# A change to a kernel

A Trainium2 kernel in raw Bass. Each change is traced through the code before it is run; then its result is given, and at the end why.

## The inputs

From the reference program:

~~~python
kernel_name = 'mk_recurrent_d2_jaxref_r8_718d5f'
~~~

The reference program's inputs, by name, type and shape:

~~~text
L0_attn_hidden_states: float32 [1, 1024, 256]
L0_attn_Wq: float32 [256, 2048]
L0_attn_bq: float32 [2048]
L0_attn_Wc: float32 [256, 1]
L0_attn_bc: float32 [1]
L0_attn_Wk: float32 [256, 128]
L0_attn_bk: float32 [128]
L0_attn_Wv: float32 [256, 128]
L0_attn_bv: float32 [128]
L0_attn_Wlk: float32 [256, 2048]
L0_attn_blk: float32 [2048]
L0_attn_Wlv: float32 [256, 2048]
L0_attn_blv: float32 [2048]
L0_attn_qn_w: float32 [128]
L0_attn_kn_w: float32 [128]
L0_attn_sink_k: float32 [16, 128]
L0_attn_sink_v: float32 [16, 128]
L0_attn_Wo: float32 [2048, 256]
L0_attn_bo: float32 [256]
L0_ffn_router_w: float32 [32, 256]
L0_ffn_gate_w: float32 [32, 96, 256]
L0_ffn_up_w: float32 [32, 96, 256]
L0_ffn_down_w: float32 [32, 256, 96]
L1_attn_Wq: float32 [2048, 256]
L1_attn_bq: float32 [2048]
L1_attn_Wk: float32 [512, 256]
L1_attn_bk: float32 [512]
L1_attn_Wv: float32 [512, 256]
L1_attn_bv: float32 [512]
L1_attn_Wo: float32 [256, 2048]
L1_attn_bo: float32 [256]
L1_attn_key_weights: float32 [32]
L1_ffn_weight: float32 [256, 256]
L1_ffn_lora_A: float32 [8, 16, 256]
L1_ffn_lora_B: float32 [8, 256, 16]
L1_ffn_router_w: float32 [8, 256]
~~~

## The kernel

This version passes the check below. Parts that the changes do not touch are left out, as marked.

~~~python
import numpy as np
import concourse.bass as bass
from concourse import mybir
from contextlib import ExitStack
F32 = mybir.dt.float32
BF16 = mybir.dt.bfloat16
FR = mybir.dt.float32r
I32 = mybir.dt.int32
U16 = mybir.dt.uint16
ALU = mybir.AluOpType
ACT = mybir.ActivationFunctionType
AX = mybir.AxisListType.X
P = 128
S = 1024
T = S // P
# ... lines 16 to 27 left out
G1, HPG, HD1 = 8, 4, 64
# ... lines 29 to 32 left out
def ge(eng, sem, value):
    if not isinstance(value, int) or value > 0:
        eng.wait_ge(sem, value)
class Link:
    def __init__(self, eng, sem, base=0):
        self.eng, self.sem, self.count, self.base = eng, sem, 0, base
# ... lines 39 to 57 left out
def build(nc, din, dout):
    with ExitStack() as ctx:
# ... lines 60 to 62 left out
        def sem(name):
            return ctx.enter_context(nc.semaphore(name))
# ... lines 65 to 105 left out
        PS = ctx.enter_context(nc.psum_tensor("PS", [P, 8, 512], F32))
# ... lines 107 to 111 left out
        def load(sp, dst, src):
            sp.dma_start(dst, src).then_inc(consts, 16)
            loads["n"] = loads.get("n", 0) + 1
        def layer_norm(tag, XN, with_loads):
# ... lines 116 to 120 left out
            with nc.Block() as block:
# ... lines 122 to 149 left out
                def _(dve):
# ... lines 151 to 161 left out
                    for t in range(T):
                        nc.vector.tensor_scalar(XN[:, t, :], X[:, t, :], MV[:, t, 0:1], SC[:, 1, t:t + 1],
                                                ALU.subtract, ALU.mult).then_inc(xn_ready, 1)
# ... lines 165 to 174 left out
                def _(act):
                    for t in range(T):
                        act.wait_ge(turned, t + 1)
                        nc.scalar.activation(XNT[:, :, t * P:(t + 1) * P],
                                             PS[:, t % 4, 0:D].rearrange("p (k n) -> p k n", k=KT),
                                             ACT.Copy).then_inc(copied, 1)
        def route(tag, LG, e0, E, K, compress):
# ... lines 182 to 208 left out
            with nc.Block() as block:
# ... lines 210 to 242 left out
                def _(act):
                    if compress:
                        act.wait_ge(c_max, 1)
                        nc.scalar.activation(MROW[0:1, 0:S], MROW[0:1, 0:S], ACT.Exp).then_inc(c_exp, 1)
# ... lines 247 to 249 left out
                    nc.scalar.activation(WT[0:E, :].rearrange("e (j n) -> e j n", j=2), PS[0:E, 1:3, :],
                                         ACT.Copy).then_inc(w_copied, 1)
# ... lines 252 to 265 left out
                def _(dve):
                    v = nc.vector
                    if compress:
# ... lines 269 to 272 left out
                        row = MROW[0:1, 0:S].rearrange("p (c r) -> p c r", r=RB)
# ... lines 274 to 277 left out
                        v.tensor_tensor(row, row, small.unsqueeze(2).to_broadcast([1, C0, RB]),
                                        ALU.subtract).then_inc(c_max, 1)
# ... lines 280 to 290 left out
                    v.tensor_tensor(buf(6), buf(0), each(T8[:, :, 0]), ALU.subtract).then_inc(shifted, 1)
# ... lines 292 to 294 left out
                    src, dst, step = 3, 4, 1
                    while step < E:
# ... lines 297 to 299 left out
                        src, dst, step = dst, src, 2 * step
# ... lines 301 to 342 left out
        MROW = BIG[:, 0:S + P + C0]
# ... lines 344 to 374 left out
        with nc.Block() as block:
            @block.sync
            def _(sp):
                def step(g, p):
                    ge(sp, h_used, UN * (g - 1))
                    sp.dma_start(WG[:, p], din["gate_t"][:, bass.ds(g * QKV, QKV)]
                                 .rearrange("(k p) n -> p k n", p=P)).then_inc(w_loaded[p], 16)
                    sp.dma_start(WU[:, p], din["up_t"][:, bass.ds(g * QKV, QKV)]
                                 .rearrange("(k p) n -> p k n", p=P)).then_inc(w_loaded[p], 16)
                    sp.dma_start(WD[:, p], din["down_t"][bass.ds(g * QKV, QKV), :]
                                 .rearrange("(c p) n -> p c n", p=P)).then_inc(w_loaded[p], 16)
                    for c, a, b, e in pieces:
                        sp.dma_start(WX[a:b, p, c, :],
                                     wt_dram[bass.ds(g * EG + e, 1), :].to_broadcast([b - a, S])
                                     ).then_inc(w_loaded[p], 16)
# ... lines 390 to 395 left out
            def _(pe):
                def down(v, p, c, n, first):
                    pe.wait_ge(h_ready, v + 1)
                    for j in range(4):
                        t = 4 * n + j
                        ins = nc.tensor.matmul(PS[:, t // 2, (t % 2) * D:(t % 2 + 1) * D],
                                               HU[:, n, j * P:(j + 1) * P], WD[:, p, c, :],
                                               start=(first and t % 2 == 0), stop=False, skip_group_check=True)
                    ins.then_inc(h_used, 1)
                def step(g, p):
                    pe.wait_ge(w_loaded[p], (g - p) * (8 * MOE_LOADS) + 16 * MOE_LOADS)
                    for c in range(CH):
                        for n in range(2):
                            v = g * UN + (2 * c + n)
                            s = (2 * c + n) % 2
                            for bank, w, used, done in ((4, WG, g_used, g_done), (5, WU, h_ready, u_done)):
                                ge(pe, used, v - 1)
                                for k in range(KT):
                                    ins = nc.tensor.matmul(PS[:, bank + 2 * s, :], w[:, p, k, c * P:(c + 1) * P],
                                                           XNT[:, k, n * 512:(n + 1) * 512],
                                                           start=(k == 0), stop=(k == KT - 1))
                                ins.then_inc(done, 1)
                            if c or n:
                                q = 2 * c + n - 1
                                down(v - 1, p, q // 2, q % 2, isinstance(g, int) and g == 0 and q < 2)
                            elif not (isinstance(g, int) and g == 0):
                                down(v - 1, 1 - p, CH - 1, 1, False)
# ... lines 423 to 429 left out
            def _(act):
                def step(g):
                    for q in range(UN):
                        v = g * UN + q
                        act.wait_ge(g_done, v + 1)
                        ge(act, h_ready, v - 1)
                        nc.scalar.activation(SG[:, q % 2, :], PS[:, 4 + 2 * (q % 2), :], ACT.Silu).then_inc(g_used, 1)
# ... lines 437 to 444 left out
            def _(dve):
                def step(g, p):
                    dve.wait_ge(w_loaded[p], (g - p) * (8 * MOE_LOADS) + 16 * MOE_LOADS)
                    for q in range(UN):
                        v = g * UN + q
                        c, n = q // 2, q % 2
                        dve.wait_ge(g_used, v + 1)
                        nc.vector.tensor_tensor(SG[:, q % 2, :], SG[:, q % 2, :],
                                                WX[:, p, c, n * 512:(n + 1) * 512], ALU.mult).then_inc(hu_link, 1)
                        dve.wait_ge(hu_link, v + 1)
                        dve.wait_ge(u_done, v + 1)
                        ge(dve, h_used, v - 1)
                        nc.vector.tensor_tensor(HU[:, q % 2, :], SG[:, q % 2, :], PS[:, 5 + 2 * (q % 2), :],
                                                ALU.mult).then_inc(h_ready, 1)
# ... lines 459 to 477 left out
        B_PJ, B_QK, B_S, B_PT, B_CTX = 0, 2, 3, 5, 6
# ... lines 479 to 481 left out
        with nc.Block() as block:
# ... lines 483 to 489 left out
            def _(dve):
# ... lines 491 to 496 left out
                for a in range(2):
                    v.tensor_tensor(C0T[:, :, a * HD0:(a + 1) * HD0], tcos,
                                    wn[:, a:a + 1, :].to_broadcast([P, T, HD0]), ALU.mult)
                    for b in range(2):
                        v.tensor_tensor(S0T[:, :, a * ROPE0 + 32 * b:a * ROPE0 + 32 * b + 32],
                                        tsin[:, :, 32 * b:32 * b + 32],
                                        wn[:, a:a + 1, 32 * (1 - b):32 * (1 - b) + 32].to_broadcast([P, T, 32]),
# ... lines 504 to 506 left out
        def real(h, n):
            return not isinstance(h, int) or 0 <= h < n
        with nc.Block() as block:
            @block.sync
            def _(sp):
                def step(h, p):
                    ge(sp, biased, T * (h - 1))
                    sp.dma_start(WR[:, p], din["w0"][:, bass.ds(h * QKV, QKV)]
                                 .rearrange("(k p) n -> p k n", p=P)).then_inc(wq_loaded[p], 16)
                    sp.dma_start(BR[:, p, :], din["b0"][bass.ds(h, 1), :].to_broadcast([P, QKV])
                                 ).then_inc(wq_loaded[p], 16)
# ... lines 518 to 523 left out
            def _(pe):
                def project(h, p, t):
                    if t == 0:
                        pe.wait_ge(wq_loaded[p], (h - p) * 16 + 32)
                    ge(pe, biased, T * h + t - 1)
                    for k in range(KT):
                        ins = nc.tensor.matmul(PS[:, B_PJ + t % 2, 0:QKV], XNT[:, k, t * P:(t + 1) * P],
                                               WR[:, p, k, :], start=(k == 0), stop=(k == KT - 1))
                    ins.then_inc(projected, 1)
                def turn(h, t):
                    pe.wait_ge(roped, 2 * h + (t // 4 + 1))
                    ge(pe, qkt_ready, T * h + t)
# ... lines 536 to 538 left out
                def scores(h, p, t):
                    b = B_S + t % 2
                    pe.wait_ge(qkt_ready, T * h + t + 1)
                    ge(pe, expd, T * h + t - 1)
# ... lines 543 to 550 left out
                def turn_p(h, t):
                    pe.wait_ge(p_ready, T * h + t + 1)
                    ge(pe, pt_ready, T * h + t)
# ... lines 554 to 557 left out
                def values(h, p, t):
# ... lines 559 to 561 left out
                    if t % 4 == 0:
                        ge(pe, ctx_copied, 2 * h + t // 4 - 1)
# ... lines 564 to 569 left out
                def step(i, p):
                    for t in range(T):
                        if real(i, H0):
                            project(i, p, t)
                        h, u = lagged(i, t, LAG_TURN)
                        if real(h, H0):
                            turn(h, u)
                        h, u = lagged(i, t, LAG_SCORES)
                        if real(h, H0):
                            scores(h, 1 - p if t >= LAG_SCORES else p, u)
                        h, u = lagged(i, t, LAG_TURN_P)
                        if real(h, H0):
                            turn_p(h, u)
                        h, u = lagged(i, t, LAG_VALUES)
                        if real(h, H0):
                            values(h, 1 - p if t >= LAG_VALUES else p, u)
# ... lines 586 to 593 left out
            def _(dve):
                v = nc.vector
                def bias(h, p, t):
                    if t == 0:
                        dve.wait_ge(wq_loaded[p], (h - p) * 16 + 32)
                    ge(dve, ctx_done, T * (h - 2) + min(t + 2, T))
                    dve.wait_ge(projected, T * h + t + 1)
                    v.tensor_tensor(RAW[:, p, t, :], PS[:, B_PJ + t % 2, 0:QKV], BR[:, p, :],
# ... lines 602 to 613 left out
                def rope(h, p, f):
                    n = 2 * h + f
                    dve.wait_ge(swapped, n + 1)
                    ge(dve, turned, T * (h - 1) + 4 * f + 4)
                    tt = slice(4 * f, 4 * f + 4)
# ... lines 619 to 630 left out
                def normalise(h, t):
                    s, u = t % 2, T * h + t
                    dve.wait_ge(expd, u + 1)
                    v.reciprocal(RS[:, s, :], LS[:, s, :]).then_inc(recip_link, 1)
# ... lines 635 to 641 left out
                def step(i, p):
                    for t in range(T):
                        h, u = lagged(i, t, LAG_SCORES + 1)
                        if real(h, H0):
                            normalise(h, u)
                        if real(i, H0):
                            bias(i, p, t)
                        if t == 0 and real(i - 1, H0):
                            rope(i - 1, 1 - p, 0)
                        if t == 4 and real(i - 1, H0):
                            rope(i - 1, 1 - p, 1)
                        h, u = lagged(i, t, LAG_SCORES)
                        if real(h, H0):
                            maxima(h, u)
                        h, u = lagged(i, t, LAG_VALUES + 1)
                        if u % 4 == 3 and real(h, H0):
                            copy_ctx(h, u // 4)
                        if t == 4 and real(i, H0):
                            square_sums(i, p, 0)
                        if t == 0 and real(i - 1, H0):
                            square_sums(i - 1, 1 - p, 1)
# ... lines 663 to 670 left out
            def _(act):
                def square(h, p, f):
                    n = 2 * h + f
                    act.wait_ge(biased, T * h + 4 * f + 4)
                    ge(act, roped, n)
                    tt = slice(4 * f, 4 * f + 4)
# ... lines 677 to 680 left out
                def copy_qk(h, t):
                    act.wait_ge(turned, T * h + t + 1)
                    nc.scalar.activation(QKT[:, :, t * P:(t + 1) * P],
                                         PS[:, B_QK, 0:256].rearrange("p (a n) -> p a n", a=2),
                                         ACT.Copy).then_inc(qkt_ready, 1)
                def exps(h, t):
                    s, u = t % 2, T * h + t
                    act.wait_ge(maxed, u + 1)
                    ge(act, p_turned, u - 1)
# ... lines 690 to 693 left out
                def copy_pt(h, t):
                    s, u = t % 2, T * h + t
                    act.wait_ge(p_turned, u + 1)
                    ge(act, ctx_done, u - 1)
                    lo = 0 if t else P
                    nc.scalar.activation(PT0[:, s, lo:2 * P], PS[:, B_PT, lo:2 * P], ACT.Copy)
                    nc.scalar.activation(PT0[0:C0 + 1, s, 2 * P:3 * P], PS[0:C0 + 1, B_PT, 2 * P:3 * P],
                                         ACT.Copy).then_inc(pt_ready, 1)
                def step(i, p):
                    for t in range(T):
                        h, u = lagged(i, t, LAG_TURN)
                        if real(h, H0):
                            copy_qk(h, u)
                        h, u = lagged(i, t, LAG_SCORES)
                        if real(h, H0):
                            exps(h, u)
                        h, u = lagged(i, t, LAG_TURN_P)
                        if real(h, H0):
                            copy_pt(h, u)
                        if t == 3 and real(i, H0):
                            square(i, p, 0)
                        if t == 7 and real(i, H0):
                            square(i, p, 1)
# ... lines 717 to 724 left out
            def _(pool):
                g = nc.gpsimd
                def scale(h, p, f):
                    n = 2 * h + f
                    link = Link(pool, nrm_link, n * (RSQRT_TENSOR_STEPS + 1))
                    tt = slice(4 * f, 4 * f + 4)
                    pool.wait_ge(summed, n + 1)
                    r = NRM[:, 2, f, :]
                    rsqrt_tensor_steps(g, link, r, NRM[:, 0, f, :], NRM[:, 1, f, :], NRM[:, 3, f, :], NC)
                    x = RAW[:, p, tt, 0:256].rearrange("p t (a d) -> p a t d", a=2)
                    for a in range(2):
                        ins = g.tensor_tensor(x[:, a], x[:, a], r.rearrange("p (a t) -> p a t", a=2)[:, a, :]
                                              .unsqueeze(2).to_broadcast([P, 4, HD0]), ALU.mult)
                    link(ins)
                    sw = TMP[:].rearrange("p a n -> p (a n)")[:, 0:512].rearrange("p (t a d) -> p t a d", t=4, a=2)
                    for a in range(2):
                        for b in range(2):
                            ins = g.tensor_tensor(sw[:, :, a, 32 * b:32 * b + 32],
                                                  x[:, a, :, 32 * (1 - b):32 * (1 - b) + 32],
                                                  S0T[:, tt, a * ROPE0 + 32 * b:a * ROPE0 + 32 * b + 32], ALU.mult)
                    ins.then_inc(swapped, 1)
                def sinks(h, p):
                    ge(pool, scored, T * (h - 1))
                    g.tensor_copy(CK[:, p, C0:C0 + 1], SKT[:, bass.ds(h, 1)]).then_inc(sink_k_set, 1)
                    pool.wait_ge(sink_k_set, h + 1)
                    ge(pool, ctx_done, T * (h - 1))
                    g.tensor_copy(CV[C0:C0 + 1, p, :], SVR[C0:C0 + 1, bass.ds(h * HD0, HD0)]).then_inc(sink_v_set, 1)
                    pool.wait_ge(sink_v_set, h + 1)
                def step(i, p):
                    if real(i - 1, H0):
                        scale(i - 1, 1 - p, 1)
                    if real(i, H0):
                        sinks(i, p)
                        scale(i, p, 0)
# ... lines 759 to 764 left out
        def output(tag, OT, WO, store):
# ... lines 766 to 768 left out
            with nc.Block() as block:
# ... lines 770 to 777 left out
                def _(pe):
                    for t in range(T):
                        ge(pe, used_o, t - 1)
# ... lines 781 to 806 left out
        W16 = BIG[:, 0:S].rearrange("p (j n) -> p j n", j=2)
        AXW = BIG[:, S:2 * S].rearrange("p (j n) -> p j n", j=2)
        with nc.Block() as block:
            @block.tensor
            def _(pe):
# ... lines 812 to 820 left out
                for t in range(T):
                    ge(pe, f_silu, t - 3)
# ... lines 823 to 828 left out
            def _(act):
                act.wait_ge(f_wide, 1)
                nc.scalar.activation(W16, PS[:, 0:2, :], ACT.Copy).then_inc(f_w, 1)
# ... lines 832 to 835 left out
            def _(dve):
                dve.wait_ge(f_w, 1)
                dve.wait_ge(f_ax, 1)
                for j in range(2):
                    nc.vector.scalar_tensor_tensor(out=AXW[:, j, :], in0=PS[:, 2 + j, :], scalar=SCALING1,
# ... lines 841 to 850 stand in the diff
        BR1 = sb1("BR1", [P, 2, QKV])
        KW = sb1("KW", [P, 2, HPG])
        KC = sb1("KC", [P, HPG])
        T1 = sb1("T1", [P, T, 2 * HD1])
        C1T, S1T = T1[:, :, 0:HD1], T1[:, :, HD1:2 * HD1]
        WO1A = sb1("WO1A", [P, NPAIR // 2, D])
        WO1B = XNT[:].rearrange("p k s -> p (k s)").rearrange("p (h n) -> p h n", n=D)
# ... lines 858 to 868 stand in the diff
        q_turned, q_upper, q_split = sem("q1_turned"), sem("q1_upper"), sem("q1_split")
# ... lines 870 to 876 stand in the diff
        NT = 4
        B_PJ, B_O, B_M, B_ST, B_T = 0, 1, 2, 4, 7
        PIECES = []
        for half in range(2):
            for j in range(NT * (half + 1)):
                first = max(half * 512, j * P)
                PIECES.append((half, j, first, (half + 1) * 512 - first,
                               PIECES[-1][4] + PIECES[-1][3] if PIECES else 0))
        NC1 = len(PIECES)
        M_PIECES = [(t, 0, (t + 1) * P, True) for t in range(NT)]
        for t in range(NT, T):
            M_PIECES += [(t, 512, (t - NT + 1) * P, True), (t, 0, 512, False)]
# ... lines 889 to 895 stand in the diff
        SLOT_Q = (10, 11)
        HEADS_Q, HEADS_M, HEADS_MT = 3, 2, 1
# ... lines 898 to 903 stand in the diff
            @block.sync
            def _(sp):
                sp.dma_start(C1T, din["cos1"].rearrange("(t p) d -> p t d", p=P)).then_inc(t1_loaded, 16)
                sp.dma_start(S1T, din["sin1"].rearrange("(t p) d -> p t d", p=P)).then_inc(t1_loaded, 16)
                def load_weights(g, p):
                    if not isinstance(g, int) or g >= 2:
                        sp.wait_ge(biased, T * (g - 1))
                    sp.dma_start(WR1[:, p], din["w1"][:, bass.ds(g * QKV, QKV)]
                                 .rearrange("(k p) n -> p k n", p=P)).then_inc(w1_loaded[p], 16)
                    sp.dma_start(BR1[:, p, :], din["b1"][bass.ds(g, 1), :].to_broadcast([P, QKV])
                                 ).then_inc(w1_loaded[p], 16)
                    sp.dma_start(KW[:, p, :], din["kw"][bass.ds(g, 1), :].to_broadcast([P, HPG])
                                 ).then_inc(w1_loaded[p], 16)
                def step(i, p):
                    for hh in range(HPG):
                        n = HPG * i + hh
                        if hh == 0 and real(i + 1, G1):
                            load_weights(i + 1, 1 - p)
# ... lines 922 to 929 stand in the diff
                sp.dma_start(WO1A[:], wo1[:, 0:NPAIR // 2, :]).then_inc(wo1_loaded, 16)
                with sp.Fori(1, G1 - 2, 2) as i:
                    step(i, 1)
                    step(i + 1, 0)
# ... lines 934 to 939 stand in the diff
                def scores(n, hh, p, c):
                    half, j, first, w, _at = PIECES[c]
                    bank = PS[:, B_ST + c % 3, 0:w]
                    if c == 0:
# ... lines 944 to 955 stand in the diff
                def maxima(n, hh, p, g, c):
                    t, first, w, last = M_PIECES[c]
                    if c == 0:
                        pe.wait_ge(q_split, 2 * n + 1)
                        if hh == 0:
                            pe.wait_ge(k_split, 2 * g + 2)
                    if c == NT:
                        pe.wait_ge(q_split, 2 * n + 2)
                    ge(pe, m_reduced, NC1 * n + c - 1)
                    bank = PS[:, B_M + c % 2, 0:w]
                    ins = nc.tensor.matmul(bank, QH[0:HD1, hh, t * P:(t + 1) * P],
                                           KH[0:HD1, p, first:first + w], start=True, stop=not last)
                    if last:
                        ins = nc.tensor.matmul(bank[:, w - P:w], IDB[:], MASK1[:], start=False, stop=True)
                    ins.then_inc(m_scored, 1)
                def turn_maxima(n, s):
                    pe.wait_ge(m_ready, n + 1)
                    ge(pe, q_split, at_most(2 * (n + HEADS_Q - HEADS_MT - 1) + 1, 2 * NHEAD))
                    nc.tensor.transpose(PS[0:T, B_T, 0:P], MN[:, s, :], ID[:]).then_inc(m_turned, 1)
                def values(n, p, c):
# ... lines 976 to 984 stand in the diff
                def project(g, p, t):
                    if t == 0:
                        pe.wait_ge(w1_scaled, g + 1)
                        ge(pe, q_split, 2 * (HPG * (g - 1) + PJ_HH + HEADS_Q))
                    ge(pe, biased, T * g + t)
                    for k in range(KT):
                        ins = nc.tensor.matmul(PS[:, B_PJ, 0:QKV], XNT[:, k, t * P:(t + 1) * P],
                                               WR1[:, p, k, :], start=(k == 0), stop=(k == KT - 1))
                    ins.then_inc(projected, 1)
                def turn_k(g, b):
                    pe.wait_ge(roped, T * g + NT * (b + 1))
                    if b == 0:
                        ge(pe, m_copied, HPG * (g - 1) + PJ_HH + HEADS_MT + 1)
                    else:
                        pe.wait_ge(biased, T * g + T)
                    for t in range(NT * b, NT * b + NT):
                        ins = nc.tensor.transpose(PS[:, B_PJ if b else B_T, (t % NT) * P:(t % NT + 1) * P],
                                                  ROT1[:, t, NQ - HD1:NQ + HD1], ID[:])
                    ins.then_inc(k_turned, 1)
                def turn_q(h, g, n, slot, b, hh):
                    if b == 0 and hh != PJ_HH:
                        ge(pe, m_copied, n + HEADS_MT + 1)
                    if b == 1:
                        ge(pe, q_split, 2 * h)
                    if hh == PJ_HH:
                        pe.wait_ge(k_split, 2 * g + 1 + b)
                    for t in range(NT * b, NT * b + NT):
                        ins = nc.tensor.transpose(PS[:, B_PJ if b else B_T, (t % NT) * P:(t % NT + 1) * P],
                                                  ROT1[:, t, slot * HD1:(slot + 2) * HD1], ID[:])
                    ins.then_inc(q_turned, 1)
                def step(i, p):
                    for hh in range(HPG):
                        n = HPG * i + hh
                        for c in range(NC1):
                            if real(n, NHEAD):
                                scores(n, hh, p, c)
                            h, k, s, g = head_at(i, p, hh, HEADS_M)
                            if real(h, NHEAD):
                                maxima(h, k, s, g, c)
                            h, k, s, g = head_at(i, p, hh, HEADS_MT)
                            if c == SLOT_MT and real(h, NHEAD):
                                turn_maxima(h, k % 2)
                            h, k, s, g = head_at(i, p, hh, -1)
                            for piece in VALUES_LATE:
                                if c == 0 and real(h, NHEAD):
                                    values(h, s, piece)
                            for piece in VALUES.get(c, []):
                                if real(n, NHEAD):
                                    values(n, p, piece)
                            if hh == PJ_HH and real(i + 1, G1):
                                if c < T:
                                    project(i + 1, 1 - p, c)
                                if c in SLOT_K:
                                    turn_k(i + 1, SLOT_K.index(c))
                            h, k, s, g = head_at(i, p, hh, HEADS_Q)
                            if c in SLOT_Q and real(h, NHEAD):
                                turn_q(h, g, n, k, SLOT_Q.index(c), hh)
                for i in (-1, 0):
                    step(i, i % 2)
                with pe.Fori(1, G1 - 2, 2) as i:
                    step(i, 1)
                    step(i + 1, 0)
                step(G1 - 1, 1)
                step(G1, 0)
            @block.vector
            def _(dve):
                v = nc.vector
                def reduce_maxima(n, s, c):
                    t, _first, w, last = M_PIECES[c]
                    if c == 0:
                        ge(dve, m_turned, n - 1)
                    dve.wait_ge(m_scored, NC1 * n + c + 1)
                    dst = MN[:, s, t:t + 1] if t < NT or not last else MN2[:, s, t - NT:t - NT + 1]
                    v.tensor_reduce(dst, PS[:, B_M + c % 2, 0:w], AX, ALU.max, negate=True).then_inc(m_reduced, 1)
# ... lines 1059 to 1061 left out
                def bias(g, p, t):
                    if t == 0:
                        ge(dve, o_done, 2 * HPG * (g - 1))
                    ge(dve, roped, T * g + t - SWAPS + 1)
                    dve.wait_ge(projected, T * g + t + 1)
                    v.tensor_tensor(V1[:, p, t, 0:HD1], PS[:, B_PJ, NQ + HD1:QKV], BR1[:, p, NQ + HD1:QKV], ALU.add)
                    v.tensor_tensor(RAW1[:, t % SWAPS, :], PS[:, B_PJ, 0:NQ + HD1], BR1[:, p, 0:NQ + HD1],
                                    ALU.add).then_inc(biased, 1)
                def rope(g, t):
                    n = T * g + t
                    if t == 0:
                        ge(dve, q_turned, 2 * HPG * g)
                        ge(dve, k_turned, 2 * g)
                    dve.wait_ge(biased, n + 1)
                    dve.wait_ge(swapped, n + 1)
                    v.tensor_tensor(ROT1[:, t, :].rearrange("p (h d) -> p h d", d=HD1),
                                    RAW1[:, t % SWAPS, :].rearrange("p (h d) -> p h d", d=HD1),
                                    C1T[:, t:t + 1, :].to_broadcast([P, HPG + 1, HD1]), ALU.mult).then_inc(rope_link, 1)
                    dve.wait_ge(rope_link, n + 1)
# ... lines 1081 to 1102 stand in the diff
                        for c in range(NC1):
                            h, k, s, g = head_at(i, p, hh, HEADS_M)
                            if real(h, NHEAD):
                                reduce_maxima(h, k % 2, c)
                            h, k, s, g = head_at(i, p, hh, HEADS_Q - 1)
# ... lines 1108 to 1117 stand in the diff
                                if ROPE_LAG <= c < T + ROPE_LAG:
                                    rope(i + 1, c - ROPE_LAG)
                                for b in range(2):
                                    if c == SLOT_K[b] + 1:
                                        lower_k(i + 1, 1 - p, b)
                            h, k, s, g = head_at(i, p, hh, HEADS_Q)
                            if c == NC1 - 1 and real(h, NHEAD):
# ... lines 1125 to 1133 stand in the diff
                with dve.Fori(1, G1 - 2, 2) as i:
                    step(i, 1)
                    step(i + 1, 0)
                step(G1 - 1, 1)
                step(G1, 0)
            @block.scalar
            def _(act):
                def exps(n, c):
                    half, _j, _first, w, at = PIECES[c]
                    if c in (0, NT):
                        ge(act, o_done, 2 * n - 1 + half)
                    act.wait_ge(scored, NC1 * n + c + 1)
                    nc.scalar.activation(PT[:, at:at + w], PS[:, B_ST + c % 3, 0:w], ACT.Exp).then_inc(expd, 1)
                def copy_maxima(h, s):
# ... lines 1148 to 1163 stand in the diff
                        for c in range(NC1):
                            if real(n, NHEAD):
                                exps(n, c)
# ... lines 1167 to 1172 stand in the diff
                            if c in SLOT_Q and real(h, NHEAD):
                                upper_q(h, k, SLOT_Q.index(c))
                for i in (-1, 0):
                    step(i, i % 2)
                with act.Fori(1, G1 - 2, 2) as i:
# ... lines 1178 to 1183 stand in the diff
                def scale_weights(g, p):
                    pool.wait_ge(w1_loaded[p], (g - p) * 24 + 48)
                    g_.tensor_tensor(KW[:, p, :], KW[:, p, :], KC[:], ALU.mult).then_inc(w1_link, 1)
                    pool.wait_ge(w1_link, g + 1)
                    for cols in [WR1[:, p, k, 0:NQ] for k in range(KT)] + [BR1[:, p, 0:NQ]]:
                        x = cols.rearrange("p (h d) -> p h d", d=HD1)
                        ins = g_.tensor_tensor(x, x, KW[:, p, :].unsqueeze(2).to_broadcast([P, HPG, HD1]), ALU.mult)
                    ins.then_inc(w1_scaled, 1)
                def swap(g, t):
                    n = T * g + t
                    pool.wait_ge(biased, n + 1)
                    ge(pool, roped, n - 1)
                    x = RAW1[:, t % SWAPS, :].rearrange("p (h d) -> p h d", d=HD1)
                    y = TMP[:, t % 2, 0:NQ + HD1].rearrange("p (h d) -> p h d", d=HD1)
                    for b in range(2):
                        ins = g_.tensor_tensor(y[:, :, 32 * b:32 * b + 32], x[:, :, 32 * (1 - b):32 * (1 - b) + 32],
                                               S1T[:, t:t + 1, 32 * b:32 * b + 32].to_broadcast([P, HPG + 1, 32]),
                                               ALU.mult)
                    ins.then_inc(swapped, 1)
                def step(g, p):
                    scale_weights(g, p)
                    for t in range(T):
                        swap(g, t)
                pool.wait_ge(ones_set, 1)
# ... lines 1208 to 1210 left out
                with pool.Fori(2, G1 - 1, 2) as g:
                    step(g, 0)
                    step(g + 1, 1)
        output("out1", OT1, [WO1A[:, c, :] for c in range(NPAIR // 2)] + [WO1B[:, c, :] for c in range(NPAIR // 2)],
               True)
def rope_tables(pos, half, rest, dim):
    inv = (np.float32(1.0) / np.power(np.float32(10000.0), np.arange(half, dtype=np.float32) * np.float32(2.0)
# ... lines 1218 to 1223 left out
def layouts(a):
# ... lines 1225 to 1242 left out
    q = a["L1_attn_Wq"].reshape(G1, HPG * HD1, D)
    k, v = (a[f"L1_attn_W{n}"].reshape(G1, HD1, D) for n in "kv")
    out["w1"] = c(np.concatenate([q, k, v], 1).reshape(G1 * QKV, D).T)
    out["b1"] = c(np.concatenate([a["L1_attn_bq"].reshape(G1, HPG * HD1), a["L1_attn_bk"].reshape(G1, HD1),
                                  a["L1_attn_bv"].reshape(G1, HD1)], 1))
    out["wo1"], out["bo1"] = c(a["L1_attn_Wo"].T), c(a["L1_attn_bo"])
    out["kw"] = c(a["L1_attn_key_weights"].reshape(G1, HPG))
# ... lines 1250 to 1265 left out
    out["cos0"], out["sin0"] = rope_tables(np.arange(S), ROPE0 // 2, HD0 - ROPE0, ROPE0)
    out["cos_e"], out["sin_e"] = rope_tables(ends, ROPE0 // 2, HD0 - ROPE0, ROPE0)
    out["cos1"], out["sin1"] = rope_tables(np.arange(S), HD1 // 2, 0, HD1)
    return out
def kernel(**inputs):
# ... lines 1271 to 1276 left out
    for name, a in layouts({k: _np.asarray(v) for k, v in inputs.items()}).items():
        arrays[f"in_{name}"] = a
        din[name] = nc.dram_tensor(f"in_{name}", a.shape, _mybir.dt.from_np(a.dtype), kind="ExternalInput").ap()
    out = nc.dram_tensor("out", (S, D), F32, kind="ExternalOutput").ap()
    build(nc, din, out)
    r = _run(nc, [arrays], core_ids=[0])
    return r.results[0]["out"].reshape(1, S, D)
~~~

## The check

Each version is built for the chip and then run in the instruction-level simulator with its race detector on. The run must end, and the outputs must be finite and agree with the reference within bounds. A version can fail by a data race, a semaphore race, a deadlock, NaN or inf, wrong values, a read of memory that it has not written, or a refusal by the build. The simulator fills memory that was never written with NaN and refuses most reads of bytes that still belong to an earlier tile.

## Change 1, to the kernel above

~~~diff
--- before.py
+++ after.py
@@ -841,10 +841,12 @@
                                                    in1=W16[:, j, :], op0=ALU.mult, op1=ALU.mult).then_inc(f_axw, 1)
         layer1_ffn.close()
         sb1 = allocator(ctx)
-        QH, QL = sb1("QH", [HD1 + 1, HPG, S], FR), sb1("QL", [HD1 + 1, HPG, S], FR)
-        KH, KL = sb1("KH", [HD1 + 1, 2, S], FR), sb1("KL", [HD1 + 1, 2, S], FR)
+        QH = sb1("QH", [P, HPG, S], FR)
+        QL = sb1("QL", [HD1 + 1, HPG, S], FR)
+        KHL = sb1("KHL", [P, 2, S], FR)
+        KH = sb1("KH", [HD1 + 1, 2, S], FR)
         PT = sb1("PT", [P, 36 * P])
-        V1 = sb1("V1", [P, 2, T, P])
+        V1 = sb1("V1", [P, 2, T, HD1 + 1])
         RAW1 = sb1("RAW1", [P, 3, QKV - HD1])
         ROT1 = sb1("ROT1", [P, T, QKV - HD1])
         WR1 = sb1("WR1", [P, 2, KT, QKV])
@@ -858,11 +860,13 @@
         MN = sb1("MN", [P, 2, T])
         MN2 = sb1("MN2", [P, 2, T // 2])
         MT = sb1("MT", [T, 2, P], FR)
-        RS1 = sb1("RS1", [HD1, 512])
+        recip_dram = nc.dram_tensor("reciprocals", (1, S), F32, kind="Internal").ap()
+        ROWS = sb1("ROWS", [P, S])
+        SR = sb1("SR", [P, 2, S // P])
         w1_loaded = [sem("w1_loaded_even"), sem("w1_loaded_odd")]
         t1_loaded, wo1_loaded, w1_scaled, w1_link = (sem("t1_loaded"), sem("wo1_loaded"), sem("w1_scaled"),
                                                      sem("w1_scale_link"))
-        ones_set = sem("ones_set")
+        ones_set, o_scaled = sem("ones_set"), sem("o1_scaled")
         projected, biased, swapped = sem("projected1"), sem("biased1"), sem("swapped1")
         rope_link, roped = sem("rope1_link"), sem("roped1")
         k_turned, k_upper, k_split = sem("k1_turned"), sem("k1_upper"), sem("k1_split")
@@ -870,7 +874,9 @@
         m_scored, m_reduced, m_ready = sem("m1_scored"), sem("m1_reduced"), sem("m1_ready")
         m_turned, m_copied, m_loaded = sem("m1_turned"), sem("m1_copied"), sem("m1_loaded")
         scored, expd = sem("scored1"), sem("expd1")
-        o_done, recip_done, o_scaled = sem("o1_done"), sem("recip1_done"), sem("o1_scaled")
+        o_done, o_copied, sum_copied = sem("o1_done"), sem("o1_copied"), sem("sum1_copied")
+        sum_spread, recip_done, recip_stored, recip_loaded = (sem("sum1_spread"), sem("recip1_done"), sem("recip1_row"),
+                                                           sem("recip1_loaded"))
         OT1 = BIG[:].rearrange("p (c s) -> p c s", c=NPAIR)
         NQ = HPG * HD1
         NHEAD = G1 * HPG
@@ -889,7 +895,8 @@
         SLOT_MT = 0
         VALUES = {2: [0], 3: [1], 4: [2], 5: [3], 7: [4, 5], 8: [6], 9: [7], 10: [8], 11: [9]}
         VALUES_LATE = [10, 11]
-        SLOT_SCALE = (6, 1)
+        SLOT_COPY = (6, 1)
+        SLOT_RECIP, SLOT_SCALE = 4, 10
         PJ_HH = 1
         ROPE_LAG = 2
         SLOT_K = (8, 10)
@@ -898,6 +905,8 @@
         SWAPS = 3
         def head_at(i, p, hh, ahead):
             return HPG * i + hh + ahead, (hh + ahead) % HPG, (p + (hh + ahead) // HPG) % 2, i + (hh + ahead) // HPG
+        def sum_row(hh):
+            return slice(HD1, HD1 + 1) if hh % 2 == 0 else slice(HD1 + 32, HD1 + 33)
         def at_most(count, limit):
             return min(count, limit) if isinstance(count, int) else count
         with nc.Block() as block:
@@ -922,8 +931,21 @@
                         h, slot, _s, _g = head_at(i, p, hh, HEADS_MT)
                         if real(h, NHEAD):
                             sp.wait_ge(m_copied, h + 1)
-                            sp.dma_start(QH[HD1:HD1 + 1, slot, :].bitcast(F32),
+                            sp.dma_start(QL[HD1:HD1 + 1, slot, :].bitcast(F32),
                                          MT[0:T, slot % 2, :].bitcast(F32)).then_inc(m_loaded, 16)
+                        h, slot, _s, _g = head_at(i, p, hh, -1)
+                        if real(h, NHEAD):
+                            row = ROWS[sum_row(slot)]
+                            sp.wait_ge(sum_copied, 2 * h + 2)
+                            sp.dma_start(SR[:, 0, :], row).then_inc(sum_spread, 16)
+                            sp.wait_ge(recip_done, h + 1)
+                            ge(sp, recip_loaded, 16 * h)
+                            sp.dma_start(recip_dram.rearrange("o (p c) -> (o p) c", p=P), SR[:, 1, :]
+                                         ).then_inc(recip_stored, 16)
+                            sp.wait_ge(recip_stored, 16 * h + 16)
+                            ge(sp, o_scaled, h)
+                            sp.dma_start(ROWS[0:HD1, :], recip_dram.to_broadcast([HD1, S])
+                                         ).then_inc(recip_loaded, 16)
                 for i in (-1, 0):
                     step(i, i % 2)
                 wo1 = din["wo1"].rearrange("(h p) n -> p h n", p=P)
@@ -934,6 +956,7 @@
                 sp.wait_ge(biased, T * G1)
                 sp.dma_start(WO1B, wo1[:, NPAIR // 2:NPAIR, :]).then_inc(wo1_loaded, 16)
                 step(G1 - 1, 1)
+                step(G1, 0)
                 sp.wait_ge(wo1_loaded, 32)
             @block.tensor
             def _(pe):
@@ -944,12 +967,11 @@
                         pe.wait_ge(m_loaded, 16 * (n + 1))
                         pe.wait_ge(ones_set, 1)
                     ge(pe, expd, NC1 * n + c - 2)
-                    kh, kl = KH[:, p, j * P:(j + 1) * P], KL[:, p, j * P:(j + 1) * P]
-                    qh, ql = QH[:, hh, first:first + w], QL[:, hh, first:first + w]
                     own = j * P >= half * 512
-                    nc.tensor.matmul(bank, kh, qh, start=True, stop=False)
-                    nc.tensor.matmul(bank, kl, qh, start=False, stop=False)
-                    ins = nc.tensor.matmul(bank, kh, ql, start=False, stop=not own)
+                    nc.tensor.matmul(bank, KHL[:, p, j * P:(j + 1) * P], QH[:, hh, first:first + w],
+                                     start=True, stop=False)
+                    ins = nc.tensor.matmul(bank, KH[:, p, j * P:(j + 1) * P], QL[:, hh, first:first + w],
+                                           start=False, stop=not own)
                     if own:
                         ins = nc.tensor.matmul(bank[:, 0:P], MASK1[:], IDB[:], start=False, stop=True)
                     ins.then_inc(scored, 1)
@@ -976,9 +998,9 @@
                     half, j, first, w, at = PIECES[c]
                     pe.wait_ge(expd, NC1 * n + c + 1)
                     if j == 0:
-                        ge(pe, o_scaled, 2 * n + half)
+                        ge(pe, o_copied, 2 * n + half)
                     end = j == NT * (half + 1) - 1
-                    ins = nc.tensor.matmul(PS[:, B_O, first - half * 512:512], V1[:, p, j, :], PT[:, at:at + w],
+                    ins = nc.tensor.matmul(PS[0:HD1 + 1, B_O, first - half * 512:512], V1[:, p, j, :], PT[:, at:at + w],
                                            start=(j == 0), stop=end)
                     if end:
                         ins.then_inc(o_done, 1)
@@ -1081,22 +1103,30 @@
                     v.tensor_tensor(ROT1[:, t, :], ROT1[:, t, :], TMP[:, t % 2, 0:NQ + HD1], ALU.add)\
                         .then_inc(roped, 1)
                 def lower_k(g, p, b):
-                    dve.wait_ge(k_upper, 2 * g + b + 1)
+                    dve.wait_ge(k_upper, 4 * g + 2 * b + 2)
                     dst = slice(b * 512, b * 512 + 512)
-                    v.tensor_tensor(KL[0:HD1, p, dst], PS[HD1:P, B_PJ if b else B_T, :], KH[0:HD1, p, dst].bitcast(F32),
-                                    ALU.subtract).then_inc(k_split, 1)
+                    v.tensor_tensor(KHL[HD1:P, p, dst], PS[HD1:P, B_PJ if b else B_T, :],
+                                    KH[0:HD1, p, dst].bitcast(F32), ALU.subtract).then_inc(k_split, 1)
                 def lower_q(h, slot, b):
-                    dve.wait_ge(q_upper, 2 * h + b + 1)
+                    dve.wait_ge(q_upper, 4 * h + 2 * b + 2)
                     dst = slice(b * 512, b * 512 + 512)
                     v.tensor_tensor(QL[0:HD1, slot, dst], PS[0:HD1, B_PJ if b else B_T, :],
                                     QH[0:HD1, slot, dst].bitcast(F32), ALU.subtract).then_inc(q_split, 1)
-                def scale(n, pair, hh, half):
+                def rows_of(pair, hh, cols):
+                    return OT1[HD1 * (hh % 2):HD1 * (hh % 2) + HD1, bass.ds(pair, 1), cols]
+                def copy_outputs(n, pair, hh, half):
                     dve.wait_ge(o_done, 2 * n + half + 1)
-                    v.reciprocal(RS1[:], PS[HD1:P, B_O, :]).then_inc(recip_done, 1)
-                    dve.wait_ge(recip_done, 2 * n + half + 1)
-                    v.tensor_tensor(OT1[HD1 * (hh % 2):HD1 * (hh % 2) + HD1, bass.ds(pair, 1),
-                                        half * 512:half * 512 + 512],
-                                    PS[0:HD1, B_O, :].unsqueeze(1), RS1[:].unsqueeze(1), ALU.mult).then_inc(o_scaled, 1)
+                    v.tensor_scalar(rows_of(pair, hh, slice(half * 512, half * 512 + 512)),
+                                    PS[0:HD1, B_O, :].unsqueeze(1), 1.0, None, ALU.mult).then_inc(o_copied, 1)
+                def reciprocals(n):
+                    dve.wait_ge(sum_spread, 16 * n + 16)
+                    ge(dve, recip_stored, 16 * n)
+                    v.reciprocal(SR[:, 1, :], SR[:, 0, :]).then_inc(recip_done, 1)
+                def scale(n, pair, hh):
+                    dve.wait_ge(o_copied, 2 * n + 2)
+                    dve.wait_ge(recip_loaded, 16 * n + 16)
+                    v.tensor_tensor(rows_of(pair, hh, slice(0, S)), rows_of(pair, hh, slice(0, S)),
+                                    ROWS[0:HD1, :].unsqueeze(1), ALU.mult).then_inc(o_scaled, 1)
                 def step(i, p):
                     for hh in range(HPG):
                         n = HPG * i + hh
@@ -1108,10 +1138,16 @@
                             if c == 0 and real(h, NHEAD):
                                 lower_q(h, k, 1)
                             h, k, s, g = head_at(i, p, hh, -1)
-                            if c == SLOT_SCALE[1] and real(h, NHEAD):
-                                scale(h, HPG // 2 * i + (hh - 1) // 2, k, 1)
-                            if c == SLOT_SCALE[0] and real(n, NHEAD):
-                                scale(n, HPG // 2 * i + hh // 2, hh, 0)
+                            pair = HPG // 2 * i + (hh - 1) // 2
+                            if real(h, NHEAD):
+                                if c == SLOT_COPY[1]:
+                                    copy_outputs(h, pair, k, 1)
+                                if c == SLOT_RECIP:
+                                    reciprocals(h)
+                                if c == SLOT_SCALE:
+                                    scale(h, pair, k)
+                            if c == SLOT_COPY[0] and real(n, NHEAD):
+                                copy_outputs(n, HPG // 2 * i + hh // 2, hh, 0)
                             if hh == PJ_HH and real(i + 1, G1):
                                 if c < T:
                                     bias(i + 1, 1 - p, c)
@@ -1125,9 +1161,7 @@
                                 lower_q(h, k, 0)
                 v.memset(KC[:], float(HD1) ** -0.5)
                 v.memset(KH[HD1:HD1 + 1, :, :].bitcast(F32), 1.0)
-                v.memset(KL[HD1:HD1 + 1, :, :].bitcast(F32), 0.0)
-                v.memset(QL[HD1:HD1 + 1, :, :].bitcast(F32), 0.0)
-                v.memset(V1[:, :, :, HD1:P], 1.0).then_inc(ones_set, 1)
+                v.memset(V1[:, :, :, HD1:HD1 + 1], 1.0).then_inc(ones_set, 1)
                 dve.wait_ge(t1_loaded, 32)
                 for i in (-1, 0):
                     step(i, i % 2)
@@ -1148,16 +1182,23 @@
                     act.wait_ge(m_turned, h + 1)
                     ge(act, m_loaded, 16 * (h - 1))
                     nc.scalar.activation(MT[:, s, :], PS[0:T, B_T, 0:P], ACT.Copy).then_inc(m_copied, 1)
+                def copy_sums(n, hh, half):
+                    act.wait_ge(o_copied, 2 * n + half + 1)
+                    ge(act, sum_spread, 16 * (n - 1))
+                    nc.scalar.activation(ROWS[sum_row(hh), half * 512:half * 512 + 512], PS[HD1:HD1 + 1, B_O, :],
+                                         ACT.Copy).then_inc(sum_copied, 1)
                 def upper_k(g, p, b):
                     ge(act, scored, NC1 * HPG * (g - 1))
                     act.wait_ge(k_turned, 2 * g + b + 1)
-                    nc.scalar.activation(KH[0:HD1, p, b * 512:b * 512 + 512], PS[HD1:P, B_PJ if b else B_T, :],
-                                         ACT.Copy).then_inc(k_upper, 1)
+                    dst, bank = slice(b * 512, b * 512 + 512), B_PJ if b else B_T
+                    nc.scalar.activation(KHL[0:HD1, p, dst], PS[HD1:P, bank, :], ACT.Copy).then_inc(k_upper, 1)
+                    nc.scalar.activation(KH[0:HD1, p, dst], PS[HD1:P, bank, :], ACT.Copy).then_inc(k_upper, 1)
                 def upper_q(h, slot, b):
                     ge(act, scored, NC1 * (h - HPG + 1))
                     act.wait_ge(q_turned, 2 * h + b + 1)
-                    nc.scalar.activation(QH[0:HD1, slot, b * 512:b * 512 + 512], PS[0:HD1, B_PJ if b else B_T, :],
-                                         ACT.Copy).then_inc(q_upper, 1)
+                    for rows in (slice(0, HD1), slice(HD1, P)):
+                        nc.scalar.activation(QH[rows, slot, b * 512:b * 512 + 512], PS[0:HD1, B_PJ if b else B_T, :],
+                                             ACT.Copy).then_inc(q_upper, 1)
                 def step(i, p):
                     for hh in range(HPG):
                         n = HPG * i + hh
@@ -1167,6 +1208,11 @@
                             h, k, s, g = head_at(i, p, hh, HEADS_MT)
                             if c == SLOT_MT and real(h, NHEAD):
                                 copy_maxima(h, k % 2)
+                            h, k, s, g = head_at(i, p, hh, -1)
+                            if c == SLOT_COPY[1] and real(h, NHEAD):
+                                copy_sums(h, k, 1)
+                            if c == SLOT_COPY[0] and real(n, NHEAD):
+                                copy_sums(n, hh, 0)
                             if hh == PJ_HH and c in SLOT_K and real(i + 1, G1):
                                 upper_k(i + 1, 1 - p, SLOT_K.index(c))
                             h, k, s, g = head_at(i, p, hh, HEADS_Q)
@@ -1178,6 +1224,7 @@
                     step(i, 1)
                     step(i + 1, 0)
                 step(G1 - 1, 1)
+                step(G1, 0)
             @block.gpsimd
             def _(pool):
                 g_ = nc.gpsimd
~~~

### Trace

1. The diff in order.
   - Buffers: QH grows to 128 partitions. KL is replaced by KHL [128, 2, S], KH keeps 65 rows, V1 shrinks to 65 columns.
   - RS1 goes. `recip_dram`, ROWS and SR come.
   - Semaphores: new `o_copied`, `sum_copied`, `sum_spread`, `recip_stored`, `recip_loaded`; `recip_done` and `o_scaled` change their counting.
   - Slots: `SLOT_COPY = (6, 1)`, `SLOT_RECIP = 4`, `SLOT_SCALE = 10`; helper `sum_row`.
   - SP: the maxima row goes to QL row 64; a chain ROWS -> SR -> DRAM -> ROWS[0:64] is added, with `step(G1, 0)`.
   - PE: `scores` uses two products instead of three; `values` waits on `o_copied` and writes PS[0:65, B_O].
   - DVE: new thresholds in `lower_k` and `lower_q`; `scale` is split into `copy_outputs`, `reciprocals`, `scale`; two memsets are removed.
   - ACT: new `copy_sums` reads PS[64:65, B_O]; `upper_k` and `upper_q` issue two copies each; `step(G1, 0)` is added.

2. Space. Per partition QH, QL, KHL and KH cost what QH, QL, KH, KL did. V1 falls from 2*8*128*4 = 8192 to 2*8*65*4 = 4160 bytes. RS1 gives back 2048; ROWS and SR cost 4096 + 64. The total falls by 1920 bytes.

3. Does the two-product score keep the value? KHL rows 0-63 hold the upper k and rows 64-127 the lower; QH holds the upper q in both halves. The first matmul therefore gives kh*qh + kl*qh. The second, KH (row 64 = 1.0) with QL (row 64 = the negated maxima), gives kh*ql minus the maximum. The algebra matches the old three products.

4. Who writes the new rows? QH rows 64-127: the second trip of `for rows in (slice(0, HD1), slice(HD1, P))`. KHL[64:128]: `lower_k`. QL row 64: the DMA with `m_loaded`, on which `scores` waits, so the removed QL memset leaves nothing unwritten. KH row 64 and V1 column 64 keep memsets before `ones_set`.

5. Split thresholds. Each (h, b) now adds 2 to `q_upper`. For h=0: b=0 waits 2, b=1 waits 4. For h=31, b=1: 4*31+4 = 128 = 2*2*32. `k_upper` goes likewise, to 4*7+4 = 32. Each wait covers both copies. Overwriting is held by `ge(act, scored, ...)`, which covers all scores of the slot's previous user. `maxima` waits on `q_split` and `k_split`, two heads before `scores` reads. This closes.

6. Operand legality. `lower_k` takes one PSUM input, one SBUF input; `copy_outputs` takes one PSUM input; `scale` reads two SBUF inputs, OT1 at partition 0 or 64 and ROWS at 0. For odd heads the quadrants differ. The Trainium skill's VectorE page says such an instruction can hang with a later one that shares a quadrant of its second read, if no wait, explicit DRAIN or held instruction stands between; ROWS starts in quadrant 0. The same page says that the compiler back end refuses differing starts for `tensor_tensor`. The old `scale` had one PSUM input, so this is new. Does the check used here see it? The check builds the kernel and simulates it; whether that build applies this refusal is not shown in the printed lines. The existing `lower_q` has only one SBUF input and settles nothing. This stays an open risk; the removal of RS1 does not decide it.

7. The DRAM chain. For head h SP waits `sum_copied` 2h+2, spreads to SR[:,0], waits `recip_done` h+1, stores, waits `recip_stored` 16h+16, waits `o_scaled` h, then loads ROWS[0:64]. DVE waits `sum_spread` 16h+16 before the reciprocal and `recip_loaded` 16h+16 before `scale`. One DMA per semaphore is in flight. SR[:,0] is rewritten only after `recip_done`; the sum rows alternate 64 / 96, and `ge(act, sum_spread, 16 * (n - 1))` covers head n-2's reader. This closes.

8. Deadlock? At head step n SP first serves `m_copied` for n+1, produced by ACT at c=0. The chain for n-1 then needs ACT at c=1 and DVE at c=4, and for `o_scaled` DVE at c=10 of the step before. From SP, PE's `scores` of n+1 waits directly only for the load already issued. For the last head, h=31 is served in `step(8, 0)` at hh=0, now run on SP and ACT as well as PE and DVE. No cycle appears.

9. Bank B_O = 1. Its readers are now two: DVE in `copy_outputs` (PS[0:64]) and ACT in `copy_sums` (PS[64:65]). ACT starts with `act.wait_ge(o_copied, 2 * n + half + 1)`, so DVE and ACT do not meet on the same half. What holds the next writer back? `values` has `ge(pe, o_copied, 2 * n + half)` at j == 0, then a `start=True` matmul into PS[0:65, B_O, ...], row 64 included. Nothing there names `sum_copied`.

10. First trip, n=0. Piece 3 ends half 0 at c=5, so `o_done` = 1. DVE at c=6 copies, `o_copied` = 1. ACT after `exps(0, 6)` waits `o_copied` >= 1 and starts reading PS[64:65, 1, :]. PE at c=7 issues `values` piece 4 (half 1, j=0), which waits `o_copied` >= 1 and overwrites columns 0-511 of the same bank. Both are released by the same increment.

11. Could another wait order them? Piece 4 waits `expd` >= 5; `scores(0, 7)` waits `expd` >= 5. ACT issues `copy_sums(0, 0, 0)` after exp 6 and before exp 7, so only an `expd` of 8 or more could imply that ACT passed it. `maxima` and `project` wait on DVE increments (`m_reduced`, `biased`), which do not follow `sum_copied` here. `sum_copied` is awaited by SP alone, and only at 2h+2.

12. Middle trip, n=12, half 0: piece 0 at c=2 waits `o_copied` >= 24 and `expd` >= 145. ACT reads head 11's half 1 at c=1, after exp 1 of head 12, also on `o_copied` >= 24. `expd` 145 is exp 0. The same gap stands. For the last head, half 1 has no successor matmul in `values`, but half 0 of head 31 repeats step 10.

13. The Trainium skill's PSUM page says a TensorE write and a ScalarE read on the same bank and quadrant at once raise an error and spoil the read. Here rows 64-95 of bank 1 are touched by both, at the same bytes.

14. Weighing. The unordered read of the sum row against the next start matmul exists for every half that has a successor, from the first head on, and nothing printed closes it. The quadrant mismatch in `scale` is less certain and may belong to a stage not in play. The forecast is a data race on PSUM bank B_O.

Verdict before the run: it fails with a data race (chance of passing: 4 in 100).

### Result

The version failed with a data race.

~~~text
PsumBankConflict: PSUM bank conflict (core 0): PE WRITE(PS) and the earlier Activation READ(PS) both use PSUM bank 1, partitions 64-95, and nothing orders them: the earlier instruction is Activation instruction #812 and engine PE is only synchronized with Activation instructions through #809.
Prior Instruction I-8399 : ACT Activation wait:S[o1_copied]>=1 out=[dt.float32@ROWS_set+65536:[[1024, 1], [1, 512]]] in=[dt.float32@PS_set+262656:[[4096, 1], [1, 512]], 0, 1, 0] func=ActivationFunctionType.Copy  update:S[sum1_copied]++1
Current Instruction I-4449 :  PE Matmult wait:S[o1_copied]>=1 out=[dt.float32@PS_set+512:[[4096, 65], [1, 512]]] in=[dt.float32@PT_set+1280:[[4608, 128], [1, 512]], dt.float32@V1_set:[[1040, 128], [1, 65]]] start_tensor_calc=True stop_tensor_calc=False tile_size=(128, 128) tile_position=(0, 0) 
~~~

## Trying a fix

Steps 9 and 10 found it. Matmult I-4449 is `values` piece 4 of head 0; Activation I-8399, ACT's #812, is `copy_sums`; both wait `o1_copied` >= 1. PE knows ACT only through #809. PE's start in bank 1 must wait for `sum_copied` instead.

~~~diff
--- before.py
+++ after.py
@@ -999,5 +999,5 @@
                     pe.wait_ge(expd, NC1 * n + c + 1)
                     if j == 0:
-                        ge(pe, o_copied, 2 * n + half)
+                        ge(pe, sum_copied, 2 * n + half)
                     end = j == NT * (half + 1) - 1
                     ins = nc.tensor.matmul(PS[0:HD1 + 1, B_O, first - half * 512:512], V1[:, p, j, :], PT[:, at:at + w],
~~~

`copy_sums` waits for the matching `o_copied`, so count 2n + half of `sum_copied` covers both readers of bank 1. No deadlock appears: copies at c=6 and c=1 need only `values` issued by c=5 and c=0, before PE's waits at c=7 and c=2. ACT's `sum_spread` wait names head n-2, already served. The open risk is the quadrant mismatch in `scale`, which may have been hidden. Chance of passing: 82 in 100.

The patched version passed the check.

The run confirms that one wait orders the matmul behind both readers; the patched version was not run on a chip. The patch cures the fault. It gives up the forbidden overlap of `copy_sums` with the next start matmul. The order could also be ACT first, with `copy_sums` waiting on `o_done`, `copy_outputs` waiting on `sum_copied` and PE keeping `o_copied`; that was not run. The forecast's "need only `values` issued by c=5 and c=0" is false: ACT's copies stand after `exps(n, 6)` and `exps(n, 1)`, so they also need those scores, which PE issues before its waits.

## Why change 1 failed

A matmul that overwrites a PSUM bank must wait for every other engine's last read in the quadrants it writes; the Trainium skill's PSUM page says that a TensorE write meeting a ScalarE read there raises `PSUM_COLLISION` and spoils the read. Before the change VectorE alone read bank B_O, and `o_scaled` was counted by its last read. A chip would be harmed whenever the two overlap (not run); a late read would find partial sums of the next half.

The trace in hindsight. Step 13 is loose: rows 64-95 are the quadrant, and the two accesses meet in row 64 alone. Steps 9 to 11 decided it. Recounted, the widths 512 + 384 + 256 + 128 give 1280, the `PT_set+1280` of the message, which makes the matmul piece 4. Step 12's 24 and 145 also hold, with 12 pieces a head.

Step 6's doubt, `scale` with OT1 at 64 and ROWS at 0 for odd heads, remains in the patched version: this check's build does not refuse it. What a chip does with it is not run.

To carry over. When a change gives a PSUM bank a second reader on another engine, check that the next matmul into that bank and quadrant is ordered after that reader's own completion, by a direct wait or through a chain of waits. A wait on the increment that released the reader does not give that order.
